# A change to a kernel

A Trainium2 kernel in Tile. Each change is traced through the code before it is run; then its result is given, and at the end why.

## The kernel

This version passes the check below. Parts that the changes do not touch are left out, as marked.

~~~python
import math
from contextlib import ExitStack
import concourse.bass as bass
import concourse.tile as tile
from concourse import mybir
from concourse.masks import make_identity
from concourse._compat import with_exitstack
F32 = mybir.dt.float32
BF16 = mybir.dt.bfloat16
FP8 = mybir.dt.float8e5
I32 = mybir.dt.int32
AF = mybir.ActivationFunctionType
ALU = mybir.AluOpType
P = 128
# ... lines 15 to 20 stand in the diff
    ctx: ExitStack,
    tc: tile.TileContext,
    x: bass.AP,
    adj: bass.AP,
    gamma1: bass.AP,
    beta1: bass.AP,
    gamma2: bass.AP,
    beta2: bass.AP,
    W1: bass.AP,
    b1: bass.AP,
    W2: bass.AP,
    b2: bass.AP,
    W: bass.AP,
    a_1: bass.AP,
    a_2: bass.AP,
    a_12: bass.AP,
    W_1: bass.AP,
    W_2: bass.AP,
    out: bass.AP,
):
    nc = tc.nc
    B, N, D = x.shape
    DFF = W1.shape[1]
    H, HD = 8, D // 8
    SLOT = 64
    NT = N // P
    NPAIR = H // 2
    DC = D // P
    FC = DFF // P
    QW = 512
    NQH = N // QW
    TPH = QW // P
    SCALE = 1.0 / math.sqrt(HD)
    const = ctx.enter_context(tc.tile_pool(name="const", bufs=1))
    xp = ctx.enter_context(tc.tile_pool(name="xp", bufs=2))
    adjp = ctx.enter_context(tc.tile_pool(name="adjp", bufs=2))
    mqp = ctx.enter_context(tc.tile_pool(name="mqp", bufs=NT + 2))
    mkp = ctx.enter_context(tc.tile_pool(name="mkp", bufs=NT))
    bigp = ctx.enter_context(tc.tile_pool(name="bigp", bufs=3))
    midp = ctx.enter_context(tc.tile_pool(name="midp", bufs=5))
    rowp = ctx.enter_context(tc.tile_pool(name="rowp", bufs=5))
    tmpp = ctx.enter_context(tc.tile_pool(name="tmpp", bufs=2))
    smallp = ctx.enter_context(tc.tile_pool(name="smallp", bufs=3))
    psc = ctx.enter_context(tc.tile_pool(name="psc", bufs=3, space=bass.MemoryType.PSUM))
    psm = ctx.enter_context(tc.tile_pool(name="psm", bufs=2, space=bass.MemoryType.PSUM))
    def sc_tile(name):
        return psc.tile([P, 2, QW], F32, tag="sc", name=name)
    def ps_tile(shape, name, dtype=F32):
        return psm.tile(shape, dtype, tag="ps", name=name)
    def load_x():
        xt = xp.tile([P, NT, D], F32, tag="x", name=f"x_{b}")
# ... lines 72 to 74 left out
        a = adjp.tile([P, N], I32, tag="adj", name=f"adj_{b}_{t}")
        nc.sync.dma_start(a, adj[bass.ds(bi, 1), t * P : (t + 1) * P, :].rearrange("o p k -> p (o k)"))
        m = mqp.tile([P, N], BF16, tag="mq", name=f"mq_{b}_{t}")
        nc.vector.tensor_scalar(m, a, 0.0, NEG, op0=ALU.is_le, op1=ALU.mult)
        return m
    ident = const.tile([P, P], F32, name="ident")
# ... lines 81 to 87 left out
        nc.scalar.dma_start(t, bass.AP(tensor=src.tensor, offset=src.offset, ap=[[0, P], [1, D]]))
# ... lines 89 to 91 left out
        nc.scalar.dma_start(t, bass.AP(tensor=src.tensor, offset=src.offset, ap=[[1, P], [P, n]]))
# ... lines 93 to 104 left out
    a1c = columns(a_1, DC, "a1c")
    a2c = columns(a_2, DC, "a2c")
    w1 = weight(W1, "w1")
    w2 = weight(W2, "w2")
    wl = weight(W, "wl")
    wa = weight(a_12, "wa")
    wo1 = weight(W_1, "wo1")
    wo2 = weight(W_2, "wo2")
    def norm_stats(src, nt, name):
        st = smallp.tile([P, nt, nc.vector.BN_STATS_DIM], F32, tag="st", name=f"st_{name}")
        mv = smallp.tile([P, nt, nc.vector.BN_AGGR_DIM], F32, tag="mv", name=f"mv_{name}")
        for t in range(nt):
            nc.vector.bn_stats(st[:, t, :], src[:, t, :])
            nc.vector.bn_aggr(mv[:, t, :], st[:, t, :])
        ve = smallp.tile([P, nt], F32, tag="ve", name=f"ve_{name}")
        nc.vector.tensor_scalar_add(ve, mv[:, :, 1], EPS)
        rs = smallp.tile([P, nt], F32, tag="rs", name=f"rs_{name}")
        nc.gpsimd.tensor_tensor(rs, ve, mhalf[:, :nt], op=ALU.pow)
        return mv, rs
    def normalize(dst, src, mv, rs, t):
        nc.vector.tensor_scalar(
            dst, src, mv[:, t, 0:1], rs[:, t : t + 1], op0=ALU.subtract, op1=ALU.mult
        )
    b = 0
    with tc.For_i(0, B, 1) as bi:
        xt = load_x()
        mq = [load_mask(t) for t in range(NT)]
        mv, rs = norm_stats(xt, NT, f"a{b}")
        h = midp.tile([P, NT, D], F32, tag="mid", name=f"h_{b}")
# ... lines 134 to 136 left out
        va = bigp.tile([P, NT, H, SLOT], F32, tag="big", name=f"va_{b}")
        nc.gpsimd.memset(va[:, :, :, HD:], 0.0)
        nc.gpsimd.memset(va[:, :, :, HD : HD + 1], 1.0)
        mv, rs = norm_stats(h, NT, f"b{b}")
        kT = bigp.tile([P, NPAIR, N], F32, tag="big", name=f"kT_{b}")
        for t in range(NT):
            nrm = tmpp.tile([P, D], F32, tag="w1", bufs=4, name=f"nrm_{b}_{t}")
# ... lines 144 to 194 left out
        mk = []
        for kt in range(NT):
# ... lines 197 to 199 left out
            m = mkp.tile([P, N], BF16, tag="mk", name=f"mk_{b}_{kt}")
# ... lines 201 to 241 left out
            rl = smallp.tile([P, TPH, 2], F32, tag="rl", name=f"rl_{b}_{pr}_{qh}")
            nc.vector.reciprocal(rl, pt[:, :, :, HD])
            ot = tmpp.tile([P, TPH, 2, HD], F32, tag="w1", bufs=4, name=f"ot_{b}_{pr}_{qh}")
# ... lines 245 to 250 left out
        before = None
# ... lines 252 to 257 left out
        mv, rs = norm_stats(h, NT, f"c{b}")
        for qh in range(NQH):
            y = rowp.tile([P, TPH, D], F32, tag="row", name=f"y_{b}_{qh}")
            yT = midp.tile([P, DC, QW], F32, tag="mid", name=f"yT_{b}_{qh}")
# ... lines 262 to 305 left out
        mv, rs = norm_stats(xt, NT, f"d{b}")
        fT = midp.tile([P, DC, N], F32, tag="mid", name=f"fT_{b}")
        for qh in range(NQH):
# ... lines 309 to 318 left out
        hT = midp.tile([P, DC, N], F32, tag="mid", name=f"hT_{b}")
        tT = midp.tile([P, DC, N], F32, tag="mid", name=f"tT_{b}")
        def project(dst, wt, src, name, bias=None):
            for oc in range(DC):
                pp = sc_tile(f"{name}_{b}_{oc}")
                for dc in range(DC):
                    for qh in range(NQH):
                        nc.tensor.matmul(
                            pp[:, qh, :],
                            wt[:, dc, oc * P : (oc + 1) * P],
                            src[:, dc, qh * QW : (qh + 1) * QW],
                            start=(dc == 0),
                            stop=(dc == DC - 1),
                        )
                pf = pp.rearrange("p c q -> p (c q)")
                if bias is None:
                    nc.scalar.copy(dst[:, oc, :], pf)
                else:
                    nc.vector.tensor_scalar_add(dst[:, oc, :], pf, bias[:, oc : oc + 1])
# ... lines 338 to 351 left out
        gw = midp.tile([P, NT, D], F32, tag="mid", name=f"gw_{b}")
        for t0 in range(0, NT, 2):
            pg = ps_tile([P, 2, D], f"pg_{b}_{t0}")
# ... lines 355 to 364 left out
        def logits(t):
            lp = sc_tile(f"lg_{b}_{t}")
            for dc in range(DC):
                for c in range(NQH):
                    nc.tensor.matmul(
                        lp[:, c, :],
                        tT[:, dc, t * P : (t + 1) * P],
                        hT[:, dc, c * QW : (c + 1) * QW],
                        start=(dc == 0),
                        stop=(dc == DC - 1),
                    )
            e = rowp.tile([P, N], F32, tag="row", name=f"e1_{b}_{t}")
            nc.scalar.activation(
                e, lp.rearrange("p c k -> p (c k)"), AF.Identity, bias=ay[:, t : t + 1]
            )
            m1 = smallp.tile([P, 3], F32, tag="m1", name=f"m1_{b}_{t}")
            nc.vector.tensor_tensor_reduce(
                e, e, mq[t], 1.0, -3.0e38, op0=ALU.add, op1=ALU.max, accum_out=m1[:, 0:1]
            )
            nc.vector.scalar_tensor_tensor(e, e, ALPHA, e, op0=ALU.mult, op1=ALU.max)
            nc.vector.scalar_tensor_tensor(
                m1[:, 1:2], m1[:, 0:1], ALPHA, m1[:, 0:1], op0=ALU.mult, op1=ALU.max
            )
            nc.vector.tensor_scalar_mul(m1[:, 2:3], m1[:, 1:2], -1.0)
            l1 = smallp.tile([P, 2], F32, tag="l1", name=f"l1_{b}_{t}")
            nc.scalar.activation(e, e, AF.Exp, bias=m1[:, 2:3], accum_out=l1[:, 0:1])
            nc.vector.reciprocal(l1[:, 1:2], l1[:, 0:1])
            return e, l1
        def attend(t, e, l1):
# ... lines 394 to 396 left out
            pT = rowp.tile([P, NT, P], F32, tag="row", name=f"pT_{b}_{t}")
# ... lines 398 to 408 left out
            z = tmpp.tile([P, D], F32, tag="w1", bufs=4, name=f"z_{b}_{t}")
            nc.scalar.copy(z, pf)
            pa = ps_tile([P, D], f"pa_{b}_{t}")
# ... lines 412 to 416 left out
            en = tmpp.tile([P, D], F32, tag="w1", bufs=4, name=f"en_{b}_{t}")
# ... lines 418 to 423 left out
        before = None
        for t in range(NT):
            e, l1 = logits(t)
            if before is not None:
                attend(*before)
            before = (t, e, l1)
        attend(*before)
@with_exitstack
def fast_path(
    ctx: ExitStack,
    tc: tile.TileContext,
    x: bass.AP,
    adj: bass.AP,
    gamma1: bass.AP,
    beta1: bass.AP,
    gamma2: bass.AP,
    beta2: bass.AP,
    W1: bass.AP,
    b1: bass.AP,
    W2: bass.AP,
    b2: bass.AP,
    W: bass.AP,
    a_1: bass.AP,
    a_2: bass.AP,
    a_12: bass.AP,
# ... lines 449 to 454 stand in the diff
    DFF = W1.shape[1]
    H, HD = 8, D // 8
    GH = 4
    NG = H // GH
    NT = N // P
    DC = D // P
    FC = DFF // P
    QW = 512
    NQH = N // QW
    TPH = QW // P
    CW = 256
    NCH = N // CW
    TPC = CW // P
# ... lines 468 to 483 stand in the diff
    pso = pool("pso", 1, space=bass.MemoryType.PSUM)
    psm = pool("psm", 3, space=bass.MemoryType.PSUM)
    def ps_tile(shape, name, dtype=F32):
        return psm.tile(shape, dtype, tag="ps", name=name)
    def fetch_mask(b, t, tag):
        halves = []
        for c in range(0, N, QW):
            a = adjp.tile([P, QW], I32, tag=f"adj{tag}", name=f"adj_{tag}_{b}_{t}_{c}")
            nc.sync.dma_start(a, adj[b, t * P : (t + 1) * P, c : c + QW])
            halves.append(a)
        return b, t, tag, halves
    def convert_mask(b, t, tag, halves, absent):
        m = mqp.tile([P, N], BF16, tag=tag, name=f"{tag}_{b}_{t}")
        for i, a in enumerate(halves):
            nc.vector.tensor_scalar(
                m[:, i * QW : (i + 1) * QW], a, 0.0, absent, op0=ALU.is_le, op1=ALU.mult
            )
        return m
    ident = const.tile([P, P], F32, name="ident")
    make_identity(nc, ident)
    identb = const.tile([P, P], BF16, name="identb")
    nc.vector.tensor_copy(identb, ident)
    ones = const.tile([P, HD], F32, name="ones")
# ... lines 507 to 511 left out
    def broadcast_row(src, name):
        t = const.tile([P, D], F32, name=name)
        nc.scalar.dma_start(t, bass.AP(tensor=src.tensor, offset=src.offset, ap=[[0, P], [1, D]]))
        return t
    def columns(src, n, name):
        t = const.tile([P, n], F32, name=name)
        nc.scalar.dma_start(t, bass.AP(tensor=src.tensor, offset=src.offset, ap=[[1, P], [P, n]]))
        return t
    def weight(src, name, pad=0):
        k, n = src.shape
        t = const.tile([P, k // P, n + pad], F32, name=name)
        nc.scalar.dma_start(t[:, :, :n], src.rearrange("(c p) n -> p c n", p=P))
        return t
    g1 = broadcast_row(gamma1, "g1")
    be1 = broadcast_row(beta1, "be1")
# ... lines 527 to 530 left out
    a1c = columns(a_1, DC, "a1c")
    a2c = columns(a_2, DC, "a2c")
    w1 = weight(W1, "w1")
    w2 = weight(W2, "w2")
# ... lines 535 to 541 stand in the diff
        return t
    def transposed(src, name):
        dst = ep.tile([P, DC, D], F32, tag="e", name=name)
        for oc in range(DC):
            pt = ps_tile([P, DC, P], f"p_{name}_{oc}")
            for ic in range(DC):
                nc.tensor.transpose(pt[:, ic, :], src[:, ic, oc * P : (oc + 1) * P], ident)
            nc.vector.tensor_copy(dst[:, oc, :], pt.rearrange("p c q -> p (c q)"))
        return dst
    def product(dst, lhs, rhs, n, name):
        for oc in range(DC):
            pp = ps_tile([P, n], f"p_{name}_{oc}")
            for kc in range(DC):
                nc.tensor.matmul(
                    pp,
                    lhs[:, kc, oc * P : (oc + 1) * P],
                    rhs[:, kc, :n],
                    start=(kc == 0),
                    stop=(kc == DC - 1),
# ... lines 561 to 572 stand in the diff
        st = smallp.tile([P, nt, nc.vector.BN_STATS_DIM], F32, tag="st", name=f"st_{name}")
        mv = smallp.tile([P, nt, nc.vector.BN_AGGR_DIM], F32, tag="mv", name=f"mv_{name}")
        for t in range(nt):
            nc.vector.bn_stats(st[:, t, :], srcs[t])
            nc.vector.bn_aggr(mv[:, t, :], st[:, t, :])
        ve = smallp.tile([P, nt], F32, tag="ve", name=f"ve_{name}")
        nc.vector.tensor_scalar_add(ve, mv[:, :, 1], EPS)
        rs = smallp.tile([P, nt], F32, tag="rs", name=f"rs_{name}")
        nc.gpsimd.tensor_tensor(rs, ve, mhalf[:, :nt], op=ALU.pow)
        return mv, rs
    def normalize(dst, src, mv, rs, t):
        nc.vector.tensor_scalar(
            dst, src, mv[:, t, 0:1], rs[:, t : t + 1], op0=ALU.subtract, op1=ALU.mult
        )
    clock = [0.0]
    deferred = []
    def defer(us, f):
        deferred.append((clock[0] + us, len(deferred), f))
        return clock[0] + us
    def run_deferred(until=0.0):
        while True:
            due = [d for d in deferred if d[0] <= max(until, clock[0])]
            if not due:
                return
            d = min(due, key=lambda d: d[:2])
            deferred.remove(d)
            d[2]()
    hs = {}
    def prologue(b, st):
        h = hs[b] = hp.tile([P, NT, D], F32, tag="h", name=f"h_{b}")
        va = st["va"] = vp.tile([P, NT, D], F32, tag="va", name=f"va_{b}")
        kT = st["kT"] = vp.tile([P, NG, N], F32, tag="kT", name=f"kT_{b}")
        stats = {}
        def load(i):
            ts = slice(i * TPC, (i + 1) * TPC)
            nc.sync.dma_start(
                h[:, ts, :], x[b, i * CW : (i + 1) * CW, :].rearrange("(t p) d -> p t d", p=P)
            )
        def measure(i, which):
            stats[which, i] = norm_stats(
                [h[:, i * TPC + j, :] for j in range(TPC)], f"{which}{b}_{i}"
            )
        def rectify(i):
            mv, rs = stats["a", i]
            nm = smallp.tile([P, TPC], F32, tag="nm", name=f"nm_{b}_{i}")
            nc.vector.scalar_tensor_tensor(
                nm, mv[:, :, 0], -1.0, rs, op0=ALU.mult, op1=ALU.mult
            )
            for j in range(TPC):
                t = i * TPC + j
                nc.scalar.activation(
                    h[:, t, :], h[:, t, :], AF.Relu, bias=nm[:, j : j + 1], scale=rs[:, j : j + 1]
                )
        def value(i):
# ... lines 627 to 643 stand in the diff
            rectify,
            lambda i: measure(i, "b"),
            value,
            turn,
        ]
        for k in range(NCH + len(steps) - 1):
            for n in reversed(range(len(steps))):
                if 0 <= k - n < NCH:
                    steps[n](k - n)
# ... lines 653 to 662 stand in the diff
            yield
            pt = ps_tile([P, NT, P], f"ptm_{b}_{qh}_{i}", BF16)
            for kt in range(NT):
                nc.tensor.transpose(pt[:, kt, :], mq[:, kt * P : (kt + 1) * P], identb)
            nc.scalar.copy(m[:, :, i * P : (i + 1) * P], pt, saturate=False)
            clock[0] += 0.5
            if i + 1 < TPH:
# ... lines 670 to 676 stand in the diff
            nc.tensor.matmul(
                den[j * HD : (j + 1) * HD, :], ones, acc[j // 2][:, j % 2, :], start=True, stop=True
            )
        ds = tmpp.tile([P, QW], F32, tag="w2", bufs=3, name=f"ds_{b}_{g}_{qh}")
        nc.scalar.copy(ds, den)
        totalled.append((b, qh, g, ds, os))
    def finish(b, qh, g, ds, os):
        h = hs[b]
        pts = []
        for n, c in (("ds", ds), ("os", os)):
            pt = ps_tile([P, TPH, P], f"pt{n}_{b}_{g}_{qh}")
            for t in range(TPH):
                nc.tensor.transpose(pt[:, t, :], c[:, t * P : (t + 1) * P], ident)
            pts.append(pt.rearrange("p t (j d) -> p t j d", d=HD))
        rl = smallp.tile([P, TPH, GH], F32, tag="rl", name=f"rl_{b}_{g}_{qh}")
        nc.vector.reciprocal(rl, pts[0][:, :, :, 0])
        ot = tmpp.tile([P, TPH, GH, HD], F32, tag="w2", bufs=3, name=f"ot_{b}_{g}_{qh}")
        nc.vector.tensor_mul(ot, pts[1], rl.unsqueeze(3).to_broadcast([P, TPH, GH, HD]))
        ho = h[:, qh * TPH : (qh + 1) * TPH, g * P : (g + 1) * P]
        nc.gpsimd.tensor_add(ho, ho, ot.rearrange("p t j d -> p t (j d)"))
    def attention(b, st):
        va, kT = st["va"], st["kT"]
        def scores(qh, g, kt):
            qs = slice(qh * QW, (qh + 1) * QW)
            sc = psc.tile([P, GH, QW], F32, tag="sc", name=f"s_{b}_{g}_{qh}_{kt}")
            for j in range(GH):
                r = slice(j * HD, (j + 1) * HD)
                nc.tensor.matmul(
                    sc[:, j, :],
                    kT[r, g, kt * P : (kt + 1) * P],
                    kT[r, g, qs],
                    start=True,
                    stop=True,
                )
# ... lines 711 to 717 stand in the diff
            return es
        acc = {}
        def weigh(qh, g, kt, es):
            if kt == 0:
                acc[g, qh] = pso.tile([P, QW], F32, tag="o", name=f"o_{b}_{g}_{qh}")
            o = acc[g, qh]
            for j in range(GH):
                nc.tensor.matmul(
                    o[j * HD : (j + 1) * HD, :],
                    va[:, kt, (g * GH + j) * HD : (g * GH + j + 1) * HD],
                    es[j // 2][:, j % 2, :],
# ... lines 729 to 731 left out
            if kt == NT - 1:
                c = tmpp.tile([P, QW], F32, tag="w2", bufs=3, name=f"os_{b}_{g}_{qh}")
                nc.vector.tensor_copy(c, o)
# ... lines 735 to 798 stand in the diff
                    yT[:, dc, :],
                    pt[:, dc, :],
                    g2[:, dc : dc + 1],
                    be2[:, dc : dc + 1],
                    op0=ALU.mult,
                    op1=ALU.add,
                )
            return yT
        def expand(c, yT):
            hid = midp.tile([P, FC, CW], F32, tag="mid", name=f"hid_{b}_{c}")
            for f0 in range(0, FC, 2):
                ph = ps_tile([P, 2, CW], f"ph_{b}_{c}_{f0}")
                for i in range(2):
                    for dc in range(DC):
                        nc.tensor.matmul(
                            ph[:, i, :],
                            w1[:, dc, (f0 + i) * P : (f0 + i + 1) * P],
# ... lines 816 to 827 left out
        def contract(c, hid):
            hid, ready = hid
            run_deferred(ready)
            for i in range(TPC):
                t = c * TPC + i
                po = ps_tile([P, D], f"po_{b}_{t}")
# ... lines 834 to 841 left out
                nc.vector.tensor_add(xt[t], po, xt[t])
                yield 3.5, True
        ft, ready1 = {}, {}
        def prepare1(c):
            mv, rs = norm_stats(xt[c * TPC : (c + 1) * TPC], f"d{b}_{c}")
            def apply():
# ... lines 848 to 854 stand in the diff
            for i in range(TPC):
                for dc in range(DC):
                    nc.tensor.transpose(
# ... lines 858 to 865 stand in the diff
                    wm[:, dc, oc * P : (oc + 1) * P],
                    fT[:, dc, qh * QW : (qh + 1) * QW],
                    start=(dc == 0),
# ... lines 869 to 877 stand in the diff
                    pg,
                    fT[:, dc, t * P : (t + 1) * P],
                    wo2[:, dc, :],
# ... lines 881 to 928 stand in the diff
                    pf,
                    fT[:, dc, t * P : (t + 1) * P],
                    wo1[:, dc, :],
                    start=(dc == 0),
                    stop=(dc == DC - 1),
# ... lines 934 to 973 stand in the diff
        prepare1(0)
        yield from contract(1, hid[1])
        hid[3] = yield from expand(3, yT[3])
        prepare1(1)
        yield from contract(2, hid[2])
        fT = midp.tile([P, DC, N], F32, tag="mid", name=f"fT_{b}")
        turn1(0, fT)
        yield 0.5, True
        prepare1(2)
        po = contract(3, hid[3])
        yield next(po)
# ... lines 985 to 1038 stand in the diff
            yield start + (end - start) * (i + 1) / n
    states = [{} for _ in range(B + 1)]
# ... lines 1041 to 1054 stand in the diff
                except StopIteration as end:
                    tail = end.value
# ... lines 1057 to 1078 stand in the diff
        places[i] = next(streams[i], None)
# ... lines 1080 to 1085 stand in the diff
            tc.add_manual_dep(
                i,
                last[i.engine],
                mybir.DependencyInfo(mybir.DependencyClass.NoSync, mybir.DependencyReason.DATA),
                reason="order",
            )
        last[i.engine] = i.name
BOUND = 72.0
# ... lines 1094 to 1121 stand in the diff
    "L1_gnn_W", "L1_gnn_a_1", "L1_gnn_a_2", "L1_gnn_a_12", "L1_gnn_W_1", "L1_gnn_W_2",
]
def kernel(**inputs):
    import numpy as _np
    import concourse.bacc as _bacc
    import concourse.tile as _tile
    from concourse import mybir as _mybir
    from concourse.bass_utils import run_bass_kernel_spmd as _run
    nc = _bacc.Bacc("TRN2", target_bir_lowering=False, num_devices=1)
    arrays, args = {}, []
    for name in _INS:
        a = _np.ascontiguousarray(inputs[name])
        arrays[f"in_{name}_dram"] = a
        args.append(nc.dram_tensor(f"in_{name}_dram", a.shape, _mybir.dt.from_np(a.dtype), kind="ExternalInput").ap())
    shape = inputs["x"].shape
    args.append(nc.dram_tensor("out_0_dram", shape, _mybir.dt.float32, kind="ExternalOutput").ap())
    with _tile.TileContext(nc) as tc:
        kernel_body(tc, *args)
    r = _run(nc, [arrays], core_ids=[0])
    return r.results[0]["out_0_dram"]
~~~

## The check

Each version is built for the chip and then run in the instruction-level simulator with its race detector on. The run must end, and the outputs must be finite and agree with the reference within bounds. A version can fail by a data race, a semaphore race, a deadlock, NaN or inf, wrong values, a read of memory that it has not written, or a refusal by the build. The simulator fills memory that was never written with NaN and refuses most reads of bytes that still belong to an earlier tile. Tile gives a tile its slot at its first write; tiles of one tag take their slots in the order in which the code first writes them, while other ready work may be reordered; a deadlock over slots is found when the kernel is built. The race detector takes semaphore waits and drains, with what follows from them, as order. Queue order serves between TensorE's matmuls and transposes, except in the row-tile case below; on another engine it does not order a compute instruction's write after an earlier compute instruction's read, whatever the distance. It also counts as data races, when nothing orders them, two engines on one PSUM bank and 32-partition quadrant, reads included; two matmuls from different row tiles of one tiling mode into one bank and quadrant; and two Pool instructions in which different Q7 cores both read or both write the same 16 partitions, the cores being counted from each operand's start partition. A wait on an engine's compute instruction covers its earlier compute instructions. Most reads of SBUF or PSUM bytes last written under another tensor's name are refused, padding included.

## Change 1, to the kernel above

~~~diff
--- before.py
+++ after.py
@@ -15,6 +15,9 @@
 EPS = 1e-5
 NEG = -(2.0**53)
 NEG8 = -57344.0
+SHIFT = 32.0
+DEN_MIN = 1.0e-24
+DEN_MAX = 1.0e36
 ALPHA = 0.2
 @with_exitstack
 def general_path(
@@ -449,6 +452,7 @@
     W_1: bass.AP,
     W_2: bass.AP,
     out: bass.AP,
+    redo: bass.AP,
 ):
     nc = tc.nc
     B, N, D = x.shape
@@ -468,16 +472,16 @@
     SCALE = 1.0 / math.sqrt(HD)
     pool = lambda name, bufs, **kw: ctx.enter_context(tc.tile_pool(name=name, bufs=bufs, **kw))
     const = pool("const", 1)
-    xbp = pool("xbp", NT + 2)
+    xbp = pool("xbp", NT)
     adjp = pool("adjp", 2)
     mqp = pool("mqp", 2)
-    mkp = pool("mkp", 2)
+    mkp = pool("mkp", 4)
     hp = pool("hp", 2)
     vp = pool("vp", 2)
     midp = pool("midp", 3)
-    ep = pool("ep", 4)
+    ep = pool("ep", 5)
     accp = pool("accp", 2)
-    lp1 = pool("lp1", 2)
+    lp1 = pool("lp1", 6)
     tmpp = pool("tmpp", 2)
     smallp = pool("smallp", 3)
     psc = pool("psc", 1, space=bass.MemoryType.PSUM)
@@ -535,7 +539,12 @@
     wo1 = weight(W_1, "wo1")
     wo2 = weight(W_2, "wo2", pad=2)
     wm = const.tile([P, DC, D], F32, name="wm")
-    w_a1 = const.tile([P, DC], F32, name="w_a1")
+    w_a2 = const.tile([P, DC], F32, name="w_a2")
+    shift = const.tile([P, 1], F32, name="shift")
+    nc.gpsimd.memset(shift, -SHIFT)
+    gw = const.tile([P, NT, D + 2], F32, name="gw")
+    nc.gpsimd.memset(gw[:, :, D + 1 : D + 2], 1.0)
+    dens = const.tile([P, B * NT], F32, name="dens")
     def staged(src, name):
         t = ep.tile([P, DC, D], F32, tag="e", name=name)
         nc.scalar.dma_start(t, src.rearrange("(c p) n -> p c n", p=P))
@@ -561,12 +570,11 @@
                 )
             nc.vector.tensor_copy(dst[:, oc, :], pp)
     wT = transposed(staged(W, "wl"), "wT")
-    waT = transposed(staged(a_12, "wa"), "waT")
     wb = ep.tile([P, DC, D], F32, tag="e", name="wb")
-    product(wb, waT, wT, D, "wb")
+    product(wb, staged(a_12, "wa"), wT, D, "wb")
     product(wm, wT, wb, D, "wm")
-    product(w_a1.unsqueeze(2), wT, a1c.unsqueeze(2), 1, "w_a1")
-    product(wo2[:, :, D : D + 1], wT, a2c.unsqueeze(2), 1, "w_a2")
+    product(w_a2.unsqueeze(2), wT, a2c.unsqueeze(2), 1, "w_a2")
+    product(wo2[:, :, D : D + 1], wT, a1c.unsqueeze(2), 1, "w_a1")
     nc.gpsimd.memset(wo2[:, :, D + 1 : D + 2], 0.0)
     def norm_stats(srcs, name):
         nt = len(srcs)
@@ -627,17 +635,18 @@
             mv, rs = stats["b", i]
             for j in range(TPC):
                 t = i * TPC + j
-                nrm = tmpp.tile([P, D], F32, tag="w1", bufs=4, name=f"nrm_{b}_{t}")
+                nrm = tmpp.tile([P, D], F32, tag="w1", bufs=5, name=f"nrm_{b}_{t}")
                 normalize(nrm, h[:, t, :], mv, rs, j)
                 nc.gpsimd.tensor_mul(nrm, nrm, g1)
                 nc.gpsimd.tensor_add(va[:, t, :], nrm, be1)
         def turn(i):
-            for j in range(TPC):
-                t = i * TPC + j
-                pt = ps_tile([P, NG, P], f"ptk_{b}_{t}")
-                for g in range(NG):
-                    nc.tensor.transpose(pt[:, g, :], va[:, t, g * P : (g + 1) * P], ident)
-                nc.scalar.copy(kT[:, :, t * P : (t + 1) * P], pt)
+            pt = ps_tile([P, NG, CW], f"ptk_{b}_{i}")
+            for g in range(NG):
+                for j in range(TPC):
+                    nc.tensor.transpose(
+                        pt[:, g, j * P : (j + 1) * P], va[:, i * TPC + j, g * P : (g + 1) * P], ident
+                    )
+            nc.scalar.copy(kT[:, :, i * CW : (i + 1) * CW], pt)
         steps = [
             load,
             lambda i: measure(i, "a"),
@@ -653,10 +662,10 @@
             clock[0] += 0.9 * (k >= 5)
             yield
     def turn_masks(b, qh, st):
-        m = st[qh] = mkp.tile([P, NT, QW], FP8, tag="mk", name=f"mk_{b}_{qh}")
         ts = list(range(qh * TPH, (qh + 1) * TPH))
         raw = fetch_mask(b, ts[0], "a")
         yield
+        m = st[qh] = mkp.tile([P, NT, QW], FP8, tag="mk", name=f"mk_{b}_{qh}")
         mq = convert_mask(*raw, NEG8)
         raw = fetch_mask(b, ts[1], "a")
         for i in range(TPH):
@@ -670,7 +679,7 @@
                 mq = convert_mask(*raw, NEG8)
             if i + 2 < TPH:
                 raw = fetch_mask(b, ts[i + 2], "a")
-    scored, weighed, totalled = [], [], []
+    scored, weighed, summed, totalled = [], [], [], []
     def total(b, qh, g, os, acc):
         den = ps_tile([P, QW], f"den_{b}_{g}_{qh}")
         for j in range(GH):
@@ -711,7 +720,10 @@
             mb = st[qh][:, kt, :].unsqueeze(1).to_broadcast([P, 2, QW])
             es = []
             for i in range(2):
-                e = ep.tile([P, 2, QW], F32, tag="e", name=f"e_{b}_{g}_{qh}_{kt}_{i}")
+                if kt == 0:
+                    e = accp.tile([P, 2, QW], F32, tag=f"acc{i}", name=f"acc_{b}_{g}_{qh}_{i}")
+                else:
+                    e = ep.tile([P, 2, QW], F32, tag="e", name=f"e_{b}_{g}_{qh}_{kt}_{i}")
                 nc.vector.tensor_tensor(e, sc[:, 2 * i : 2 * i + 2, :], mb, op=ALU.add)
                 nc.scalar.activation(e, e, AF.Exp, scale=SCALE)
                 es.append(e)
@@ -735,64 +747,68 @@
                 weighed.append((b, qh, g, c, sums[g, qh]))
         sums = {}
         def add_up(qh, g, kt, es):
-            if kt == 0:
-                sums[g, qh] = [
-                    accp.tile([P, 2, QW], F32, tag=f"acc{i}", name=f"acc_{b}_{g}_{qh}_{i}")
-                    for i in range(2)
-                ]
             for e, a in zip(es, sums[g, qh]):
-                nc.gpsimd.dma_start(a, e, accum_op=ALU.bypass if kt == 0 else ALU.add)
+                nc.gpsimd.dma_start(a, e, accum_op=ALU.add)
         units = [(qh, g, kt) for qh in range(NQH) for g in range(NG) for kt in range(NT)]
         for u in units:
             es = scores(*u)
             go_on()
-            ready = defer(4.0, lambda u=u, es=es: add_up(*u, es))
-            scored.append((ready, weigh, (*u, es)))
+            qh, g, kt = u
+            if kt == 0:
+                sums[g, qh] = es
+            else:
+                defer(1.5, lambda u=u, es=es: add_up(*u, es))
+            scored.append((weigh, (*u, es)))
             yield
     def go_on():
-        was_weighed, was_totalled = weighed[:], totalled[:]
-        weighed.clear()
-        totalled.clear()
+        was_weighed, was_summed, was_totalled = weighed[:], summed[:], totalled[:]
+        for l in (weighed, summed, totalled):
+            l.clear()
         if scored:
-            ready, f, args = scored.pop()
-            run_deferred(ready)
+            f, args = scored.pop()
             f(*args)
-        for args in was_weighed:
+        summed.extend(was_weighed)
+        for args in was_summed:
             total(*args)
         for args in was_totalled:
             finish(*args)
         clock[0] += 2.0
     def close_attention():
-        for _ in range(3):
+        for _ in range(4):
             go_on()
             yield
-    def rest(b, tail):
+    def prepare(b, st, c):
+        h = hs[b]
+        ts = range(c * TPC, (c + 1) * TPC)
+        mv, rs = norm_stats([h[:, t, :] for t in ts], f"c{b}_{c}")
+        def apply():
+            y = tmpp.tile([P, TPC, D], F32, tag="y", name=f"y_{b}_{c}")
+            for i, t in enumerate(ts):
+                normalize(y[:, i, :], h[:, t, :], mv, rs, i)
+            st["y", c] = y, None
+        st["y", c] = None, defer(5.0, apply)
+    def rest(b, st, tail):
         h = hs[b]
         xt = []
-        for t in range(NT):
-            xt.append(xbp.tile([P, D], F32, tag="xb", name=f"xb_{b}_{t}"))
-            nc.sync.dma_start(xt[t], x[b, t * P : (t + 1) * P, :])
+        def load(c):
+            for t in range(c * TPC, (c + 1) * TPC):
+                xt.append(xbp.tile([P, D], F32, tag="xb", name=f"xb_{b}_{t}"))
+                nc.sync.dma_start(xt[t], x[b, t * P : (t + 1) * P, :])
         def add_residuals(t):
             nc.gpsimd.tensor_add(h[:, t, :], h[:, t, :], b2r)
             nc.gpsimd.tensor_add(xt[t], xt[t], h[:, t, :])
-        y, ready = {}, {}
-        def prepare(c):
-            ts = range(c * TPC, (c + 1) * TPC)
-            mv, rs = norm_stats([h[:, t, :] for t in ts], f"c{b}_{c}")
-            def apply():
-                y[c] = tmpp.tile([P, TPC, D], F32, tag="y", name=f"y_{b}_{c}")
-                for i, t in enumerate(ts):
-                    normalize(y[c][:, i, :], h[:, t, :], mv, rs, i)
-                    defer(4.0 * i + 2.0, lambda t=t: add_residuals(t))
-            ready[c] = defer(3.0, apply)
         def turn(c):
-            run_deferred(ready[c])
+            if st["y", c][1] is not None:
+                run_deferred(st["y", c][1])
+            y = st["y", c][0]
+            for i in range(TPC):
+                defer(4.0 * i + 2.0, lambda t=c * TPC + i: add_residuals(t))
             yT = tmpp.tile([P, DC, CW], F32, tag="yT", name=f"yT_{b}_{c}")
             pt = ps_tile([P, DC, CW], f"pty_{b}_{c}")
             for dc in range(DC):
                 for i in range(TPC):
                     nc.tensor.transpose(
-                        pt[:, dc, i * P : (i + 1) * P], y[c][:, i, dc * P : (dc + 1) * P], ident
+                        pt[:, dc, i * P : (i + 1) * P], y[:, i, dc * P : (dc + 1) * P], ident
                     )
             for dc in range(DC):
                 nc.vector.tensor_scalar(
@@ -848,7 +864,7 @@
                 ft[c] = tmpp.tile([P, TPC, D], F32, tag="y", name=f"ft_{b}_{c}")
                 for i in range(TPC):
                     normalize(ft[c][:, i, :], xt[c * TPC + i], mv, rs, i)
-            ready1[c] = defer(3.0, apply)
+            ready1[c] = defer(5.0, apply)
         def turn1(c, fT):
             run_deferred(ready1[c])
             pt = ps_tile([P, DC, CW], f"ptf_{b}_{c}")
@@ -858,8 +874,8 @@
                         pt[:, dc, i * P : (i + 1) * P], ft[c][:, i, dc * P : (dc + 1) * P], ident
                     )
             nc.scalar.activation(fT[:, :, c * CW : (c + 1) * CW], pt, AF.Relu)
-        def project(qh, oc, fT, tT):
-            pp = ps_tile([P, QW], f"ptT_{b}_{oc}_{qh}")
+        def project(qh, oc, fT, uT):
+            pp = ps_tile([P, QW], f"puT_{b}_{oc}_{qh}")
             for dc in range(DC):
                 nc.tensor.matmul(
                     pp,
@@ -869,9 +885,9 @@
                     stop=(dc == DC - 1),
                 )
             nc.scalar.activation(
-                tT[:, oc, qh * QW : (qh + 1) * QW], pp, AF.Identity, bias=w_a1[:, oc : oc + 1]
-            )
-        def values(t, fT, gw):
+                uT[:, oc, qh * QW : (qh + 1) * QW], pp, AF.Identity, bias=w_a2[:, oc : oc + 1]
+            )
+        def values(t, fT):
             pg = ps_tile([P, D + 2], f"pg_{b}_{t}")
             for dc in range(DC):
                 nc.tensor.matmul(
@@ -881,48 +897,31 @@
                     start=(dc == 0),
                     stop=(dc == DC - 1),
                 )
-            (nc.vector.tensor_copy if t % 2 else nc.scalar.copy)(gw[:, t, :], pg)
-        def logits(t, c, e):
-            lg = ps_tile([P, QW], f"lg_{b}_{t}_{c}")
-            for dc in range(DC):
-                nc.tensor.matmul(
-                    lg,
-                    tT[:, dc, t * P : (t + 1) * P],
-                    fT[:, dc, c * QW : (c + 1) * QW],
-                    start=(dc == 0),
-                    stop=(dc == DC - 1),
-                )
-            nc.scalar.activation(
-                e[:, c * QW : (c + 1) * QW], lg, AF.Identity, bias=gw[:, t, D : D + 1]
-            )
-        def soften(t, e, mq):
-            m1 = smallp.tile([P, 3], F32, tag="m1", name=f"m1_{b}_{t}")
-            l1 = smallp.tile([P, 2], F32, tag="l1", name=f"l1_{b}_{t}")
-            def mask():
-                nc.vector.tensor_tensor_reduce(
-                    e, e, mq, 1.0, -3.0e38, op0=ALU.add, op1=ALU.max, accum_out=m1[:, 0:1]
-                )
-                nc.vector.scalar_tensor_tensor(e, e, ALPHA, e, op0=ALU.mult, op1=ALU.max)
+            (nc.vector.tensor_copy if t % 2 else nc.scalar.copy)(gw[:, t, : D + 1], pg[:, : D + 1])
+        def weights(c, i):
+            lg = ps_tile([P, 2, CW], f"lg_{b}_{c}_{i}")
+            for j in range(2):
+                for dc in range(DC):
+                    nc.tensor.matmul(
+                        lg[:, j, :],
+                        uT[:, dc, (2 * i + j) * P : (2 * i + j + 1) * P],
+                        fT[:, dc, c * CW : (c + 1) * CW],
+                        start=(dc == 0),
+                        stop=(dc == DC - 1),
+                    )
+            e = lp1.tile([P, 2, CW], F32, tag="e1", name=f"e1_{b}_{c}_{i}")
+            qs = slice(c % 2 * CW, (c % 2 + 1) * CW)
+            for j in range(2):
+                kt = 2 * i + j
                 nc.vector.scalar_tensor_tensor(
-                    m1[:, 1:2], m1[:, 0:1], ALPHA, m1[:, 0:1], op0=ALU.mult, op1=ALU.max
-                )
-                nc.vector.tensor_scalar_mul(m1[:, 2:3], m1[:, 1:2], -1.0)
-            def exponentiate():
-                nc.scalar.activation(e, e, AF.Exp, bias=m1[:, 2:3], accum_out=l1[:, 0:1])
-            defer(1.0, mask)
-            defer(4.5, exponentiate)
-            ready = defer(6.5, lambda: nc.vector.reciprocal(l1[:, 1:2], l1[:, 0:1]))
-            return l1, ready
-        def turn_weights(t, e, half):
-            pt = ps_tile([P, TPH, P], f"ptp_{b}_{t}_{half}")
-            for i in range(TPH):
-                k = half * TPH + i
-                nc.tensor.transpose(pt[:, i, :], e[:, k * P : (k + 1) * P], ident)
-            pT = lp1.tile([P, TPH, P], F32, tag="pT", bufs=3, name=f"pT_{b}_{t}_{half}")
-            nc.scalar.copy(pT, pt)
-            return pT
+                    e[:, j, :], lg[:, j, :], gw[:, kt, D : D + 1], st[c // 2][:, kt, qs],
+                    op0=ALU.add, op1=ALU.add,
+                )
+            nc.vector.scalar_tensor_tensor(e, e, ALPHA, e, op0=ALU.mult, op1=ALU.max)
+            ready = defer(2.5, lambda: nc.scalar.activation(e, e, AF.Exp, bias=shift))
+            return e, ready
         def own(t):
-            z = tmpp.tile([P, D], F32, tag="w1", bufs=4, name=f"z_{b}_{t}")
+            z = tmpp.tile([P, D], F32, tag="w1", bufs=5, name=f"z_{b}_{t}")
             pf = ps_tile([P, D], f"pf_{b}_{t}")
             for dc in range(DC):
                 nc.tensor.matmul(
@@ -934,40 +933,46 @@
                 )
             nc.scalar.activation(z, pf, AF.Identity, bias=minus1)
             return z
-        def attend(t, pTs, l1, z):
-            pa = ps_tile([P, D], f"pa_{b}_{t}")
+        def attend(t, es):
+            run_deferred(max(ready for _, ready in es))
+            z = own(t)
+            pa = ps_tile([P, D + 2], f"pa_{b}_{t}")
             for kt in range(NT):
                 nc.tensor.matmul(
                     pa,
-                    pTs[kt // TPH][:, kt % TPH, :],
-                    gw[:, kt, :D],
+                    es[kt // 2][0][:, kt % 2, t % TPC * P : (t % TPC + 1) * P],
+                    gw[:, kt, :],
                     start=(kt == 0),
                     stop=(kt == NT - 1),
                 )
-            nc.vector.scalar_tensor_tensor(z, pa, l1[:, 1:2], z, op0=ALU.mult, op1=ALU.add)
-            en = tmpp.tile([P, D], F32, tag="w1", bufs=4, name=f"en_{b}_{t}")
+            n = b * NT + t
+            rl = smallp.tile([P, 1], F32, tag="l1", name=f"l1_{b}_{t}")
+            nc.vector.tensor_copy(dens[:, n : n + 1], pa[:, D + 1 : D + 2])
+            nc.vector.reciprocal(rl, dens[:, n : n + 1])
+            nc.vector.scalar_tensor_tensor(z, pa[:, :D], rl, z, op0=ALU.mult, op1=ALU.add)
+            en = tmpp.tile([P, D], F32, tag="w1", bufs=5, name=f"en_{b}_{t}")
             def store():
                 nc.vector.scalar_tensor_tensor(en, en, 1.0, xt[t], op0=ALU.min, op1=ALU.add)
                 nc.vector.scalar_tensor_tensor(z, z, -1.0, en, op0=ALU.max, op1=ALU.add)
                 nc.sync.dma_start(out[b, t * P : (t + 1) * P, :], z)
             defer(1.0, lambda: nc.scalar.activation(en, z, AF.Exp, bias=ones[:, 0:1]))
-            defer(3.0, store)
-        prepare(0)
-        yield 0.0, True
-        prepare(1)
-        yield 0.0, True
+            defer(6.0, store)
+        load(0)
         yT = {0: turn(0)}
+        load(1)
         yield 0.5, True
         hid = {0: (yield from expand(0, yT[0]))}
         yT[1] = turn(1)
         yield 0.5, True
         yield from tail()
-        prepare(2)
+        prepare(b, st, 2)
+        load(2)
         hid[1] = yield from expand(1, yT[1])
         yT[2] = turn(2)
         yield 0.5, True
-        prepare(3)
+        prepare(b, st, 3)
         yield from contract(0, hid[0])
+        load(3)
         hid[2] = yield from expand(2, yT[2])
         yT[3] = turn(3)
         yield 0.5, True
@@ -985,54 +990,37 @@
         turn1(1, fT)
         yield 0.5, True
         yield from po
-        tT = midp.tile([P, DC, N], F32, tag="mid", name=f"tT_{b}")
-        gw = midp.tile([P, NT, D + 2], F32, tag="gw", bufs=1, name=f"gw_{b}")
+        uT = midp.tile([P, DC, N], F32, tag="mid", name=f"uT_{b}")
         prepare1(3)
-        raw = fetch_mask(b, 0, "b")
+        t = 0
         for qh in range(NQH):
             for oc in range(DC):
-                project(qh, oc, fT, tT)
+                project(qh, oc, fT, uT)
                 yield 1.75, True
-                if (qh, oc) == (0, 1):
-                    turn1(2, fT)
+                if qh == 0:
+                    turn1(2 + oc, fT)
                     yield 0.5, True
-                for i in range(2):
-                    values(qh * TPH + oc * 2 + i, fT, gw)
-                    yield 0.9, i == 1
-                if (qh, oc) == (0, 1):
-                    turn1(3, fT)
-                    yield 0.5, True
-        mq = convert_mask(*raw, NEG)
-        raw = fetch_mask(b, 1, "b")
-        def weights(t, e, l1):
-            run_deferred(l1[1])
-            z = own(t)
-            return [turn_weights(t, e, i) for i in range(2)], z
+                for _ in range(2):
+                    values(t, fT)
+                    t += 1
+                    yield 0.9, t % 2 == 0
         before = None
-        for t in range(NT):
-            e = lp1.tile([P, N], F32, tag="e1", name=f"e1_{b}_{t}")
-            for c in range(NQH):
-                logits(t, c, e)
-                yield 1.75, c == 0
-            l1 = soften(t, e, mq)
-            if before is not None:
-                pTs, z = weights(*before)
+        for c in range(NCH):
+            es = []
+            for i in range(NT // 2):
+                es.append(weights(c, i))
                 yield 1.75, True
-            if t + 1 < NT:
-                mq = convert_mask(*raw, NEG)
-            if t + 2 < NT:
-                raw = fetch_mask(b, t + 2, "b")
-            if before is not None:
-                attend(before[0], pTs, before[2][0], z)
-                yield 3.5, False
-            before = (t, e, l1)
+                if before is not None and i == 1:
+                    for t in range(TPC):
+                        attend((c - 1) * TPC + t, before)
+                        yield 4.3, True
+            before = es
         def tail():
-            pTs, z = weights(*before)
-            yield 1.75, True
-            attend(before[0], pTs, before[2][0], z)
-            yield 3.5, True
+            for i in range(TPC):
+                attend((NCH - 1) * TPC + i, before)
+                yield 4.3, True
         return tail
-    B_US = 151.0
+    B_US = 138.0
     def spread(pieces, n, start, end):
         yield start
         for i, _ in enumerate(pieces):
@@ -1041,14 +1029,14 @@
     def stream_a():
         for b in range(B):
             yield from spread(attention(b, states[b]), 32, b, b + 1)
-        yield from spread(close_attention(), 3, B, B + 0.05)
+        yield from spread(close_attention(), 4, B, B + 0.05)
     def stream_b():
-        tail = lambda: iter([(5.3, True)])
+        tail = lambda: iter([(8.6, True)])
         for b in range(B):
             done = 0.0
-            place = b + 0.93
+            place = b + 0.98
             yield place
-            pieces = rest(b, tail)
+            pieces = rest(b, states[b], tail)
             while True:
                 try:
                     us, others = next(pieces)
@@ -1057,22 +1045,25 @@
                     break
                 clock[0] += us
                 done += us
-                if done == 0.0:
-                    place += 0.03
-                elif others:
+                if others:
                     place = b + 1 + done / B_US
                 yield place
         for us, _ in tail():
             clock[0] += us
             yield B + 1
+    def stream_p():
+        for b in range(B):
+            for c in range(2):
+                yield b + 0.85 + 0.05 * c
+                prepare(b, states[b], c)
     def stream_c():
         for b in range(B):
             yield from spread(prologue(b, states[b]), 9, b - 0.6, b - 0.05)
     def stream_m():
         for b in range(B):
             for qh in range(NQH):
-                yield from spread(turn_masks(b, qh, states[b]), 5, b + 0.5 * qh - 0.44, b + 0.5 * qh - 0.03)
-    streams = [stream_a(), stream_b(), stream_c(), stream_m()]
+                yield from spread(turn_masks(b, qh, states[b]), 5, b + 0.5 * qh - 0.23, b + 0.5 * qh - 0.03)
+    streams = [stream_a(), stream_b(), stream_p(), stream_c(), stream_m()]
     places = [next(s, None) for s in streams]
     while any(p is not None for p in places):
         i = min((p, i) for i, p in enumerate(places) if p is not None)[1]
@@ -1080,6 +1071,23 @@
         run_deferred()
     clock[0] += 100.0
     run_deferred()
+    good = ep.tile([P, B * NT], F32, tag="e", name="good")
+    nc.vector.tensor_scalar(good, dens, DEN_MIN, None, op0=ALU.is_ge)
+    nc.vector.scalar_tensor_tensor(good, dens, DEN_MAX, good, op0=ALU.is_le, op1=ALU.mult)
+    seen = smallp.tile([P, 2], F32, tag="seen", name="seen")
+    nc.vector.tensor_reduce(seen[:, 0:1], good, axis=mybir.AxisListType.X, op=ALU.add)
+    sq = ep.tile([P, DC * D + 2 * DC], F32, tag="e", name="sq")
+    for src, o, n in ((wm, 0, DC * D), (w_a2, DC * D, DC), (wo2[:, :, D], DC * D + DC, DC)):
+        src = src.rearrange("p c n -> p (c n)") if len(src.shape) == 3 else src
+        nc.vector.tensor_tensor(sq[:, o : o + n], src, src, op=ALU.mult)
+    nc.vector.tensor_reduce(seen[:, 1:2], sq, axis=mybir.AxisListType.X, op=ALU.add)
+    pn = ps_tile([1, 2], "pn")
+    nc.tensor.matmul(pn, ones[:, 0:1], seen, start=True, stop=True)
+    fit = smallp.tile([1, 2], F32, tag="fit", name="fit")
+    nc.vector.tensor_scalar(fit[:, 0:1], pn[:, 0:1], float(P * B * NT), None, op0=ALU.is_ge)
+    nc.vector.tensor_scalar(fit[:, 1:2], pn[:, 1:2], 1.0e4, None, op0=ALU.is_le)
+    nc.vector.tensor_mul(fit[:, 0:1], fit[:, 0:1], fit[:, 1:2])
+    nc.vector.tensor_scalar(redo, fit[:, 0:1], -1.0, 1.0, op0=ALU.mult, op1=ALU.add)
     last = {}
     for i in nc.cur_bb.bb.instructions:
         if i.engine in last:
@@ -1094,28 +1102,32 @@
 def kernel_body(tc, x, adj, gamma1, beta1, *rest):
     nc = tc.nc
     D = x.shape[2]
-    with tc.tile_pool(name="bound", bufs=1) as pool:
-        r = pool.tile([1, 2, D], F32, name="bound_rows")
-        for i, src in enumerate((gamma1, beta1)):
-            nc.sync.dma_start(
-                r[:, i, :], bass.AP(tensor=src.tensor, offset=src.offset, ap=[[0, 1], [1, D]])
-            )
-        m = pool.tile([1, 2], F32, name="bound_max")
-        nc.vector.tensor_reduce(
-            m, r, axis=mybir.AxisListType.X, op=ALU.max, apply_absolute_value=True
-        )
-        s = pool.tile([1, 1], F32, name="bound_sum")
-        nc.vector.tensor_scalar_mul(s, m[:, 1:2], math.sqrt(32.0))
-        nc.vector.scalar_tensor_tensor(s, m[:, 0:1], 16.0, s, op0=ALU.mult, op1=ALU.add)
-        flag = pool.tile([1, 1], I32, name="bounded")
-        nc.vector.tensor_scalar(
-            flag, s, math.sqrt(BOUND * math.sqrt(32.0)), None, op0=ALU.is_le
-        )
+    with tc.tile_pool(name="flags", bufs=1) as flags:
+        flag = flags.tile([1, 1], I32, name="bounded")
+        redo = flags.tile([1, 1], I32, name="redo")
+        with tc.tile_pool(name="bound", bufs=1) as pool:
+            r = pool.tile([1, 2, D], F32, name="bound_rows")
+            for i, src in enumerate((gamma1, beta1)):
+                nc.sync.dma_start(
+                    r[:, i, :], bass.AP(tensor=src.tensor, offset=src.offset, ap=[[0, 1], [1, D]])
+                )
+            m = pool.tile([1, 2], F32, name="bound_max")
+            nc.vector.tensor_reduce(
+                m, r, axis=mybir.AxisListType.X, op=ALU.max, apply_absolute_value=True
+            )
+            s = pool.tile([1, 1], F32, name="bound_sum")
+            nc.vector.tensor_scalar_mul(s, m[:, 1:2], math.sqrt(32.0))
+            nc.vector.scalar_tensor_tensor(s, m[:, 0:1], 16.0, s, op0=ALU.mult, op1=ALU.add)
+            nc.vector.tensor_scalar(
+                flag, s, math.sqrt(BOUND * math.sqrt(32.0)), None, op0=ALU.is_le
+            )
+        nc.vector.tensor_scalar(redo, flag, -1.0, 1.0, op0=ALU.mult, op1=ALU.add)
         bounded = nc.values_load(flag[0:1, 0:1], min_val=0, max_val=1)
-    with tc.If(bounded > 0) as cond:
-        fast_path(tc, x, adj, gamma1, beta1, *rest)
-    with cond.Else():
-        general_path(tc, x, adj, gamma1, beta1, *rest)
+        with tc.If(bounded > 0):
+            fast_path(tc, x, adj, gamma1, beta1, *rest, redo)
+        again = nc.values_load(redo[0:1, 0:1], min_val=0, max_val=1)
+        with tc.If(again > 0):
+            general_path(tc, x, adj, gamma1, beta1, *rest)
 _INS = [
     "x", "adj", "L0_gnn_gamma1", "L0_gnn_beta1", "L0_gnn_gamma2", "L0_gnn_beta2",
     "L0_gnn_W1", "L0_gnn_b1", "L0_gnn_W2", "L0_gnn_b2",
~~~

### Trace

1. Hunks, in the order of the diff.
 - Constants `SHIFT`, `DEN_MIN`, `DEN_MAX`; new argument `redo`.
 - Pools: `xbp` NT+2 to NT, `mkp` 2 to 4, `ep` 4 to 5, `lp1` 2 to 6.
 - `w_a2`, `shift`, `gw`, `dens` in `const`; the `wm` product is transposed and `a1c`/`a2c` swap.
 - `nrm`/`z`/`en` get 5 slots; `turn` fills one [P,2,256] bank; the `mk` tile is made later.
 - A `summed` stage is added; the kt==0 exponentials are written straight into `accp`; `add_up` is deferred by 1.5.
 - `prepare` moves to `stream_p`; x loads go per chunk.
 - Second attention is computed with keys on partitions (`weights`, `attend`), with a fixed shift and a ones column.
 - Places and `B_US` change; an end test writes `redo`; `kernel_body` has two `If`s.

2. Sizes. The 32 units with D=256 give NT=8, NG=2, DC=2, N=1024. DFF is not printed; FC=8 is assumed. Bytes per partition:
 - `xbp` 8192, `adjp` 4096 (tag `adjb` has gone), `mqp` 4096, `mkp` 4·4096=16384, `hp` 16384, `vp` 32768.
 - `midp` 24576, `ep` 20480, `accp` 16384, `lp1` 6·2048=12288, `tmpp` 5120+6144+4096+4096=19456. These sum to 175104.
 - Constants: ident, identb and ones 896; three rows 3072; w1 and w2 16384; wo1, wo2, wm 6176; gw 8256; small ones about 800. About 35600.
 - `smallp` about 1060, flags 64.
 The total is about 211800. The Trainium skill's SBUF page leaves about 208 KiB, so it fits by about 1 KiB under that assumption. PSUM is 4+1+3 banks, and `pa`/`pg` of 258 floats and `lg` of 512 floats each fit one bank.

3. Algebra. `product` gives lhs^T·rhs. Now wb = a12^T·W^T and wm = W·a12^T·W^T. `project` gives u_k = wm^T f_k + w_a2 = W·a12·W^T f_k + w_a2. `weights` gives lg[k,q] = u_k·f_q, that is f_q W a12 W^T f_k + w_a2·f_q, plus `gw[:, kt, D]` = w_a1·f_k. The old form put a1 on the key and a2 on the query as well. Equal.

4. Is the mask in the right orientation? `st[c // 2][:, kt, qs]` has keys on partitions and queries along the half; c=3 gives half 1, columns 256:512. Correct. A masked logit of about -57344 becomes about -11469 after ALPHA, and Exp gives 0. The denominator is the ones column D+1; `values` writes only `: D + 1`, so the memset survives. A constant shift cancels in the ratio unless it under- or overflows, which `good` tests. A row with no neighbour would give 0·inf before the redo; the input data is not printed.

5. Operands. `scalar_tensor_tensor` reads one PSUM tensor, a pointer scalar and an FP8 SBUF tensor, so only one tensor comes from PSUM. The two groups in `lg` are sequential: the second `start=True` clears only the bits of a finished group, whose data stays, as the PSUM page states.

6. `ep`. Unit k+2 needs slots five and six, so one tile of unit k must be free. `weigh(k)` is traced in unit k+1. `add_up(k)` is due 1.5 after its defer, and `go_on` in unit k+1 adds 2.0, so the main loop's `run_deferred()` traces it before unit k+2. At most four tiles are live at that point. It closes.

7. The accumulator is now also an operand of `weigh`. Could `add_up(1)` change acc before `weigh(0)` reads it? Unit 1 runs `scores(1)`, then `go_on` (`weigh(0)`), then `defer(... add_up)`. The read is traced first, so Tile orders the accumulating DMA after it. `total` must follow `add_up(7)`: after last unit u, u+1 weighs, u+2 moves the entry to `summed`, u+3 totals and u+4 finishes. `add_up(7)` is traced after u+1 at the latest. `close_attention` now makes four calls, which is exactly enough.

8. Does `prepare` read h before `finish` updates it? Chunks 0 and 1 are read at b+0.85 and b+0.90; qh=0 finishes near b+0.6. Chunks 2 and 3: the last `finish` is in unit 3 of the next batch, at b+1.094. `prepare(b, st, 2)` comes after 0.5+7+0.5+8.6=16.6, at b+1.120, if `expand` yields about 7. Its yield line is left out; even about 4 gives 1.099. Narrow, but ordered. For the last batch the closing ends at B+0.05.

9. `mk` lifetimes. Mask (b+2,0) takes the slot of (b,0), and is first written no earlier than b+1.81 (first piece 1.77, step 0.04). Rest pieces total about 136.6 of `B_US` 138. Chunk c=1's last `weights` runs at about 103.7/138, b+1.751. It is before the overwrite. Chunks 2 and 3 use (b,1), replaced only past b+2.27.

10. `lp1`. Four tiles of `before` plus i=0,1 make six; the attends at i==1 come before i=2 needs a slot. The tail runs before any later `weights`. Closed by `before is not None and i == 1`.

11. `xbp` with eight slots. In the next `rest`, load(0) and load(1) need slots of t=0..3, stored long before. load(2) follows the tail and needs t=4,5, stored 6.0 after their attends. load(3) needs t=6,7: the tail is followed by an expand, a turn and a contract, about 14.5, so the stores are traced. Each load precedes the `turn` that defers `add_residuals`.

12. `w1` with five slots: two attends 4.3 apart with 6.0 stores hold four tiles, and each `nrm` is complete when traced. Tag `y`: y0 and y1 fill both slots from b+0.85, after `turn1(3)` of the earlier rest; y2 comes after `turn(1)`. `mv`/`rs` with three: the prologue holds two, its last use is at 0.828 before `stream_p`, and `prepare1` adds one for 5.0 while its calls are at least 7 apart. `midp`: hid1' is first written after the tail's `own`, the last reader of fT.

13. `gw` as one constant tile: the next batch's `values` come long after the tail's `attend`. `dens` columns b·NT+t are all written before `good`. `wo2[:, :, D]` has two dims of DC elements, matching `n`.

14. `redo` is written before the first `If` and inside it, then loaded. Should the fast test fail, `general_path` rewrites `out` after the `If`. The flags pool adds 64 bytes to the general path, whose total cannot be formed from the printed lines.

15. Weighing. No fault is found. The riskiest new access is DMA accumulation into the tile that `weigh(0)` reads, closed by `go_on()` standing before `defer(1.5, ...)`. What remains is the thin SBUF margin and the narrow place of `prepare(b, st, 2)`. The forecast is a pass.

Verdict before the run: it passes the check (chance of passing: 77 in 100).

### Result

The version passed the check. It also gave the right result on a Trainium2 chip.

## Why change 1 passed

A near version deadlocked:

~~~text
DeadlockException: Deadlock detected!
Tile adj_a_0_6_0_699 (needed by I-700, InstDMACopy from kernel.py::496) is waiting for a slot of tag 'adja' of pool 'adjp' (bufs=2); all of that tag's slots are held by adj_a_0_5_0_628, adj_a_0_5_512_630.
Tile e_0_1_0_3_1_662 (needed by I-663, InstTensorTensor from kernel.py::727) is waiting for a slot of tag 'e' of pool 'ep' (bufs=5); all of that tag's slots are held by e_0_1_0_1_0_611, e_0_1_0_1_1_614, e_0_1_0_2_0_637, e_0_1_0_2_1_640, e_0_1_0_3_0_659.
Tile s_0_1_0_4_703 (needed by I-704, InstMatmult from kernel.py::713) is waiting for a slot of tag 'sc' of pool 'psc' (bufs=1); all of that tag's slots are held by s_0_1_0_3_654.
[cut]
~~~

From that version to this one (the hunks that bear on the fault; 8 others are left out):

~~~diff
--- before.py
+++ after.py
@@ -758,5 +758,5 @@
                 sums[g, qh] = es
             else:
-                defer(3.0, lambda u=u, es=es: add_up(*u, es))
+                defer(1.5, lambda u=u, es=es: add_up(*u, es))
             scored.append((weigh, (*u, es)))
             yield
~~~

The tightest place is tag `e`: five slots, two tiles per unit with kt above 0. An `e` tile is freed only after `weigh` and the `add_up` DMA. With `defer(1.5, ...)`, the 2.0 that the next `go_on()` adds makes `add_up(1)` due, so the driver traces it before `scores` of kt=3.

The near version used 3.0, so unit 2's 2.0 did not suffice. The message shows both tiles of kt=1, both of kt=2 and one of kt=3 holding all five slots, with the Vector add I-663 waiting.

Late tracing alone need not close a cycle. Likely what closes it is the previous group's `finish`, traced in the `go_on()` of kt=3. Its `tensor_mul` stands behind I-663 on Vector, its `nc.gpsimd.tensor_add(ho, ...)` needs that product, and the `add_up` DMA stands behind that on Pool, because the closing loop links each engine's instructions in traced order. This fits a deadlock in g=1, since no `finish` precedes kt=3 of the first group. The cut message names no Pool instruction. The waits on `sc` and `adja` are likely consequences: I-663 is itself the last reader of the held `sc` tile, and the `convert_mask` that reads the held `adja` tiles likely stands behind it on Vector.

The deciding rule, from code and message: a slot's last reader must not stand in its engine's order behind work that depends on the instruction waiting for that slot.

The trace in hindsight. The forecast was right. Step 6 decided it: due after 1.5, with 2.0 added per unit, so at most four `e` tiles are live before `scores` of unit k+2. It did not follow the chain through `finish` and Pool that makes a late `add_up` fatal, and step 15 ranked another access as riskier.

Steps 2, 8, 9 and 11 rested on an assumed FC=8 or on the left-out yields of `expand`. The result settles that the build finds space and that the narrow `prepare(b, st, 2)` place gives no wrong result.

To carry over. When a deferral decides when a pool tile's last reader is traced, count the slots taken before that point, and check whether the reader's engine queue has earlier work that depends on the instruction waiting for the slot.
